# A change to a kernel

A Trainium2 kernel in raw Bass. Each change is traced through the code before it is run; then its result is given, and at the end why.

## The inputs

From the reference program:

~~~python
kernel_name = 'mk_seq_preln_d1_jaxref_r4_537309'
_drawn_inputs = setup_inputs
def setup_inputs(seed: int=0):
    np.random.seed(seed)
    _w = jnp.asarray
    def _L0_attn_setup():
        import jax, jax.numpy as jnp
        import numpy as np
        B, T, E, H = (2, 512, 256, 16)
        D = E // H
        key = jax.random.key(seed)
        k = jax.random.split(key, 6)
        return {'x': jax.random.normal(k[0], (B, T, E), dtype=jnp.float32), 'w_att_val': jax.random.normal(k[1], (H, D, D), dtype=jnp.float32) * (6.0 / D) ** 0.5, 'wv_w': jax.random.normal(k[2], (E, E), dtype=jnp.float32) * E ** (-0.5), 'wv_b': jnp.zeros((E,), dtype=jnp.float32), 'out_w': jax.random.normal(k[3], (E, E), dtype=jnp.float32) * E ** (-0.5), 'out_b': jnp.zeros((E,), dtype=jnp.float32)}
    _L0_attn_in = _L0_attn_setup()
    def _L0_ffn_setup():
        import jax, jax.numpy as jnp
        import numpy as np
        BLOCK = 16
        _GRID = jnp.array([0.0, 0.5, 1.0, 1.5, 2.0, 3.0, 4.0, 6.0], dtype=jnp.float32)
        _MID = jnp.array([0.25, 0.75, 1.25, 1.75, 2.5, 3.5, 5.0], dtype=jnp.float32)
        def fp4_quant_dequant(x):
            shape = x.shape
            xb = x.reshape(shape[:-1] + (shape[-1] // BLOCK, BLOCK))
            scale = jnp.max(jnp.abs(xb), axis=-1, keepdims=True) / 6.0
            scale = jnp.maximum(scale, jnp.float32(1e-12))
            xn = xb / scale
            idx = jnp.searchsorted(_MID, jnp.abs(xn))
            q = _GRID[idx] * jnp.sign(xn) * scale
            return q.reshape(shape)
        def fp4_linear(x, w):
            xq = fp4_quant_dequant(x)
            wq = fp4_quant_dequant(w)
            return jnp.einsum('bsk,nk->bsn', xq, wq)
        key = jax.random.key(seed)
        k1, k2, k3, k4 = jax.random.split(key, 4)
        H, I = (256, 704)
        x = jax.random.normal(k1, (4, 1024, H), dtype=jnp.float32)
        w_gate = jax.random.normal(k2, (I, H), dtype=jnp.float32) * 0.02
        w_up = jax.random.normal(k3, (I, H), dtype=jnp.float32) * 0.02
        w_down = jax.random.normal(k4, (H, I), dtype=jnp.float32) * 0.02
        return {'x': x, 'w_gate': w_gate, 'w_up': w_up, 'w_down': w_down}
    _L0_ffn_in = _L0_ffn_setup()
    _d = {'L0_attn_x': _L0_attn_in['x'], 'L0_attn_w_att_val': _L0_attn_in['w_att_val'], 'L0_attn_wv_w': _L0_attn_in['wv_w'], 'L0_attn_wv_b': _L0_attn_in['wv_b'], 'L0_attn_out_w': _L0_attn_in['out_w'], 'L0_attn_out_b': _L0_attn_in['out_b'], 'L0_ffn_w_gate': _L0_ffn_in['w_gate'], 'L0_ffn_w_up': _L0_ffn_in['w_up'], 'L0_ffn_w_down': _L0_ffn_in['w_down']}
    _x0 = _d['L0_attn_x']
    _d['L0_attn_x'] = jax.random.normal(jax.random.fold_in(jax.random.key(seed), 1), (16, 512, 256), dtype=_x0.dtype)
    del _x0
    return _d
def setup_inputs(seed=0):
    import zlib
    import numpy as np
    out = dict(_drawn_inputs(seed))
    spreads = {'L0_attn_wv_b': (0.0, 0.1), 'L0_attn_out_b': (0.0, 0.1)}
    factors = {}
    for name, (base, spread) in spreads.items():
        noise = np.random.default_rng([zlib.crc32(name.encode()), seed]).standard_normal(out[name].shape)
        drawn = base * np.exp(spread * noise) if base else spread * noise
        out[name] = jnp.asarray(drawn.astype(out[name].dtype))
    for name, factor in factors.items():
        out[name] = (out[name] * factor).astype(out[name].dtype)
    return out
~~~

## The kernel

This version passes the check below. Parts that the changes do not touch are left out, as marked.

~~~python
import concourse.bass as bass
from concourse import mybir
from contextlib import ExitStack
F32 = mybir.dt.float32
F32R = mybir.dt.float32r
ALU = mybir.AluOpType
ACT = mybir.ActivationFunctionType
AX = mybir.AxisListType
P = 128
B, T, E = 16, 512, 256
H, D = 16, 16
I = 704
TT = T // P
TILES = B * TT
HALVES = E // P
HH = H // HALVES
QUAD = 4
QUADS = H // QUAD
# ... lines 19 to 21 left out
VW = 32
KM = 4 * D
# ... lines 24 to 30 left out
def spread(ap, n):
    return ap.unsqueeze(2).broadcast_to([ap.shape[0], ap.shape[1], n])
def blocks(ap):
    return ap.rearrange("p (k n) -> p k n", n=BLK)
def normalized(dve, xn_row, x_row, mean, rstd):
    return dve.tensor_scalar(xn_row.rearrange("p (a d h) -> p a d h", d=D, h=HH),
                             x_row.rearrange("p o (a h d) -> p (o a) d h", d=D, h=HH),
                             mean, rstd, ALU.subtract, ALU.mult)
def wait(eng, semaphore, count):
    if not (isinstance(count, int) and count <= 0):
        eng.wait_ge(semaphore, count)
def rounds(eng, body, first, loop, last, unroll=2):
    for n in range(first, unroll * loop[0]):
# ... lines 44 to 49 left out
def build(nc, x, w_att, wv_w, wv_b, out_w, out_b, w_gate, w_up, w_down, out):
    def dram(name, shape, dt):
        return nc.dram_tensor(name, shape, dt, kind="Internal").ap()
    x_rows = dram("x_rows", [B, HALVES, 4, D, HH, T], F32)
    q_rows = dram("q_rows", [B, HALVES, 2, D, HH, T], F32)
    max_rows = dram("max_rows", [B * QUADS, 2 * QUAD * TT, TT, 32], F32)
# ... lines 56 to 58 left out
    with whole:
        def sb(name, shape, dt=F32, ctx=whole):
            return ctx.enter_context(nc.sbuf_tensor(name, shape, dt))
# ... lines 62 to 64 left out
        splits = sb("splits", [P, 4, HALVES, T], F32R)
# ... lines 66 to 73 left out
        sems = {n: whole.enter_context(nc.semaphore(n)) for n in
# ... lines 75 to 99 left out
def first_block(nc, ctx, x, w_att, wv_w, wv_b, out_w, out_b, w_gate, w_up, w_down,
                xn, splits, v_dense, stats, mean_var, rstd, minus_half, eps, ident, x_all, out_T, out_bias,
                x_rows, q_rows, gate_up_kept, down_kept, sems, qw_high, qw_low, vw_high, vw_low, v_bias):
    def sb(name, shape, dt=F32):
        return ctx.enter_context(nc.sbuf_tensor(name, shape, dt))
    def pb(name, shape):
        return ctx.enter_context(nc.psum_tensor(name, shape, F32))
    def sem(name):
        return ctx.enter_context(nc.semaphore(name))
# ... lines 109 to 126 left out
    turn_bank = [pb(f"turn_bank{k}", [P, 4, P]) for k in range(2)]
    x_bank = [pb(f"x_half{a}", [P, T]) for a in range(HALVES)]
    q_bank = [pb(f"q_half{a}", [P, T]) for a in range(HALVES)]
    v_bank = [pb(f"v_tiles{a}", [P, 2, E]) for a in range(2)]
# ... lines 131 to 135 left out
    x_first, gu_loaded, dn_loaded, vw_loaded, ow_loaded, qw_loaded, bias_loaded, kept = (
        sem(n) for n in ("x_first", "gu_loaded", "dn_loaded", "vw_loaded", "ow_loaded", "qw_loaded",
                         "bias_loaded", "kept"))
    ident_zero, ident_made, qw_zero, consts = sem("ident_zero"), sem("ident_made"), sem("qw_zero"), sem("consts")
    vw_ordered, turned, moved = sem("vw_ordered"), sem("turned"), sem("moved")
    qw_high_done, qw_split, vw_high_done, vw_split = (
        sem(n) for n in ("qw_high_done", "qw_split", "vw_high_done", "vw_split"))
    x_turned, xl_done, q_made, ql_done, v_made, v_done = (
        sem(n) for n in ("x0_turned", "x0_low_done", "q0_made", "q0_low_done", "v0_made", "v0_done"))
    dn_quantized = sem("dn_quantized")
    amax_done, scale_done, inverse_done, units_done, mag_done, shifted, unshifted, quantized = (
        sem(n) for n in ("amax_done", "scale_done", "inverse_done", "units_done", "mag_done", "shifted",
                         "unshifted", "quantized"))
    def chunk(tiles, at, width, first):
        flat = [t[:, :, :].rearrange("p r e -> p (r e)")[:, at:at + width] for t in tiles]
        k = slice((first + at) // BLK, (first + at + width) // BLK)
# ... lines 152 to 154 left out
    CHUNKS.append(chunk((dn, dn_units, dn_mag), 0, HALVES * I, NGU * E))
# ... lines 156 to 160 left out
    for c, (r, n) in enumerate(GU_CHUNKS):
        for a in range(HALVES):
            TURNS.append(([gu[:, k, a * P:(a + 1) * P] for k in range(r, r + n)],
                          gate_up_T[:, a, r * P:(r + n) * P], (quantized, c + 1)))
    for n in range(HALVES):
        TURNS.append(([dn[:, n, at:at + w] for at, w in FK[0:4]], down_T[:, 0:4, n * P:(n + 1) * P],
                      (dn_quantized, 1)))
    for k, (at, w) in enumerate(FK[4:]):
        TURNS.append(([dn[:, n, at:at + w] for n in range(HALVES)], down_T[0:w, 4 + k, :],
                      (dn_quantized, 1)))
    with nc.Block() as block:
        @block.sync
        def _(sp):
# ... lines 174 to 176 left out
            def store(a, dst, rows):
                for k, t in enumerate(rows):
# ... lines 179 to 210 left out
        def _(pool):
# ... lines 212 to 219 left out
            for n in range(HALVES):
                pool.tensor_copy(vw_dh[:, n, :].rearrange("p (a d h) -> p a d h", d=D, h=HH),
                                 vw[:, n, :].rearrange("p (a h d) -> p a d h", d=D, h=HH)).then_inc(vw_ordered, 1)
            pool.wait_ge(consts, 2)
            for d in range(2):
                pool.wait_ge(mv_done, TT * (d + 1))
                wait(pool, xn_done, TT * d)
                pool.tensor_tensor(rstd[:, :], mean_var[:, :, 1], eps[:, :], ALU.add).then_inc(rstd_base, 1)
# ... lines 228 to 233 left out
        def _(act):
            def move(n):
                src, dst, _ = TURNS[n]
                act.wait_ge(turned, n + 1)
                rows = dst.shape[0]
                bank = turn_bank[n % 2][0:rows, 0:len(src), :]
                if len(dst.shape) == 2:
                    bank = bank.rearrange("p n t -> p (n t)")
                elif dst.shape[1] != len(src):
                    bank = bank.rearrange("p (a n) t -> p a (n t)", a=dst.shape[1])
                act.activation(dst, bank, ACT.Copy).then_inc(moved, 1)
# ... lines 245 to 248 left out
            for k in range(HH):
                act.dma_start(qw[k:P:HH, :, k * D:(k + 1) * D], w_att[k:H:HH].rearrange("a d e -> d a e"))\
                   .then_inc(qw_loaded, 16)
            move(0)
            for a in range(HALVES):
                act.wait_ge(x_turned, a + 1)
                act.activation(xh[:, a, :], x_bank[a][:, :], ACT.Copy).then_inc(xh_done, 1)
            magnitude(0)
            for a in range(HALVES):
                act.wait_ge(q_made, a + 1)
                act.activation(qh[:, a, :], q_bank[a][:, :], ACT.Copy, scale=D ** -0.5).then_inc(qh_done, 1)
# ... lines 260 to 305 left out
        def _(dve):
            def statistics(d):
                wait(dve, mv_done, TT * d)
                for s in range(TT):
                    dve.bn_stats(stats[:, s, :], x_all[:, d * TT + s:d * TT + s + 1, :]).then_inc(bn_done, 1)
            def aggregate(d):
                dve.wait_ge(bn_done, TT * (d + 1))
                wait(dve, xn_done, TT * d)
# ... lines 314 to 329 left out
            def invert(c):
                dve.wait_ge(scale_done, c + 1)
                dve.reciprocal(CHUNKS[c][4], CHUNKS[c][3]).then_inc(inverse_done, 1)
# ... lines 333 to 346 left out
            def low_q(a):
                dve.wait_ge(qh_done, a + 1)
                dve.scalar_tensor_tensor(out=ql[:, a, :], in0=q_bank[a][:, :], scalar=D ** -0.5,
# ... lines 350 to 357 left out
            turned_cols = [qw[:, a, :].rearrange("p (h e) -> p e h", e=D) for a in range(HALVES)]
# ... lines 359 to 391 left out
            for a in range(2):
                dve.wait_ge(v_made, a + 1)
                dve.tensor_tensor(v_dense[:, 2 * a:2 * a + 2, :], v_bank[a][:, :, :],
                                  v_bias[:, :].unsqueeze(1).broadcast_to([P, 2, E]), ALU.add).then_inc(v_done, 1)
# ... lines 396 to 411 left out
def attention_block(nc, ctx, x, max_rows, xn, splits, v_dense, stats, mean_var, rstd, minus_half, eps, ident,
                    x_all, out_T, out_bias, x_rows, q_rows, gate_up_kept, down_kept, sems,
                    qw_high, qw_low, vw_high, vw_low, v_bias):
    def sb(name, shape, dt=F32):
        return ctx.enter_context(nc.sbuf_tensor(name, shape, dt))
    def pb(name, shape):
        return ctx.enter_context(nc.psum_tensor(name, shape, F32))
    def sem(name):
        return ctx.enter_context(nc.semaphore(name))
    q_stack = [sb(f"q_stack{g}", [P, PAIRS, T], F32R) for g in range(QUADS)]
    x_stack = [sb(f"x_stack{g}", [P, PAIRS, T], F32R) for g in range(QUADS)]
    max_stack = [sb(f"max_stack{u}", [P, PAIRS, T], F32R) for u in range(2)]
    max_ones = sb("max_ones", [P, 1, P], F32R)
    x_mid = sb("x_mid", [P, E])
    one = sb("one", [P, 1])
    raw = [sb(f"raw_{n}", [P, T]) for n in "xq"]
    xh, xl, qh, ql = (splits[:, k] for k in range(4))
# ... lines 429 to 443 stand in the diff
        sems[n] for n in ("bn_done", "mv_done", "rstd_base", "rstd_done", "xn_done", "xh_done",
                          "qh_done"))
    stored = [sems[f"stored{a}"] for a in range(HALVES)]
    x_loaded, ffn_loaded = sem("x_loaded"), sem("ffn_loaded")
    STACK = ROWS * 3 * 16
    pool_set, v_spread = sem("pool_set"), sem("v_spread")
    x_low, q_low, x_centred = sem("x_low"), sem("q_low"), sem("x_centred")
# ... lines 451 to 463 stand in the diff
    BY_ACT = [kind for kind in ALL if kind[0] in "xq" or kind[:4] == "turn"]
    BY_DVE = [kind for kind in ALL if kind not in BY_ACT]
    TILES_IN_RING = []
# ... lines 467 to 476 stand in the diff
        return ring[AT[tile] % len(ring)]
    def stands(kind, b):
        if not isinstance(b, int):
            return True
        if b < 0 or b > B:
            return False
        return {0: kind not in FINISH, B - 1: kind not in PREPARE,
                B: kind in FINISH}.get(b, True)
    def use(kind, b, kinds=ALL):
        order = [k for k in kinds if stands(k, b)]
        if isinstance(b, int):
            before = sum(stands(k, n) for n in range(b) for k in kinds)
        else:
            before = len(kinds) * b - sum(k in FINISH for k in kinds)
        return before + order.index(kind)
    def uses_before(b, kinds):
        if isinstance(b, int):
            return sum(stands(k, n) for n in range(b) for k in kinds)
        return len(kinds) * b - sum(k in FINISH for k in kinds)
    def in_ring(tile, b):
        if tile is None:
            return False
        if isinstance(tile, str):
            return stands(tile, b)
# ... lines 501 to 516 stand in the diff
            n, c, probe = AT[tile], b, b if isinstance(b, int) else 2
            while True:
                n -= len(ring)
                if n < 0:
                    n, c, probe = n + len(TILES_IN_RING), c - 1, probe - 1
                if isinstance(b, int) and c < -1:
                    break
                if in_ring(TILES_IN_RING[n], c):
                    semaphore, count = emptied(TILES_IN_RING[n], c)
                    size = emptied(TILES_IN_RING[n], probe)[1]
                    if semaphore not in counts or size > sample[semaphore]:
                        counts[semaphore], sample[semaphore] = count, size
                    break
        return list(counts.items())
    def prepared(c):
# ... lines 532 to 541 stand in the diff
        return 2 * (place % ROWS) + place // ROWS
    def row_tile(tile, m):
        return tile[KM * m:KM * m + KM, :, :]
    with nc.Block() as block:
        @block.gpsimd
        def _(pool):
            def fill(n, at, value):
                wait(pool, pool_set, n)
                pool.memset(at, value).then_inc(pool_set, 1)
                return n + 1
            def set_up():
                n = 0
# ... lines 554 to 559 left out
                for k in range(QUADS):
                    n = fill(n, v[k][:, :, :, D:VW], 0.0)
                for k in range(QUADS):
                    n = fill(n, v[k][:, :, :, D:D + 1], 1.0)
                return n
            def deviation(d):
                pool.wait_ge(mv_done, TT * (d + 1))
                wait(pool, xn_done, TT * d)
                pool.tensor_tensor(rstd[:, :], mean_var[:, :, 1], eps[:, :], ALU.add).then_inc(rstd_base, 1)
                pool.wait_ge(rstd_base, d + 1)
                pool.tensor_tensor(rstd[:, :], rstd[:, :], minus_half[:, :], ALU.pow).then_inc(rstd_done, 1)
            def split_maxima(i, g, start):
                u, n = g % 2, QUAD * TT
                pool.wait_ge(m_used, n * (i + 1))
                if not start:
                    pool.wait_ge(m_turned, i - 1)
                pool.tensor_tensor(max_cols[u][:, 0:n].bitcast(F32R), neg_max[u][:, :],
                                   one[:, :].broadcast_to([P, n]), ALU.mult).then_inc(m_split, 1)
                pool.wait_ge(m_split, i + 1)
                pool.tensor_tensor(max_cols[u][:, n:2 * n].bitcast(F32R), neg_max[u][:, :],
                                   max_cols[u][:, 0:n], ALU.subtract).then_inc(m_low, 1)
            def ready_values(b, g, first):
                i = QUADS * b + g
                if not first:
                    pool.wait_ge(sum_used, uses_before(b, BY_DVE))
                pool.wait_ge(xn_done, TT * (b + 1))
                if not first:
                    pool.wait_ge(pv_done, 2 * (i - QUADS) + 2)
                at = x_all[:, bass.ds(i, 1), :].rearrange("p o e -> p (o e)")
# ... lines 589 to 599 stand in the diff
                    (raw[0], xh, xl, xh_done, x_low) if kind[0] == "x" else
                    (raw[1], qh, ql, qh_done, q_low))
                pool.wait_ge(kept_used, use(kind, b, BY_ACT) + 1)
                pool.wait_ge(stored[a], STORES * (b + 1))
                pool.tensor_tensor(high[:, a, :], at[:, :], one[:, :].broadcast_to([P, T]), ALU.mult).then_inc(high_done, 1)
                pool.wait_ge(high_done, HALVES * (b + 1) + a + 1)
                pool.tensor_tensor(low[:, a, :], at[:, :], high[:, a, :].bitcast(F32), ALU.subtract)\
                    .then_inc(low_done, 1)
            def normalize(d, s):
                if s == 0:
                    pool.wait_ge(rstd_done, d + 1)
                    pool.wait_ge(misc_ready, use("x1", d - 2) + 1)
                else:
                    pool.wait_ge(xn_done, TT * d + s)
                pool.tensor_tensor(x_mid[:, :], x_all[:, bass.ds(d * TT + s, 1), :].rearrange("p o e -> p (o e)"),
                                   mean_var[:, s, 0:1].broadcast_to([P, E]), ALU.subtract).then_inc(x_centred, 1)
                pool.wait_ge(x_centred, TT * (d - 2) + s + 1)
                pool.tensor_tensor(xn[:, s, :].rearrange("p (a d h) -> p a d h", d=D, h=HH),
                                   x_mid[:, :].rearrange("p (a h d) -> p a d h", d=D, h=HH),
                                   rstd[:, s:s + 1].unsqueeze(2).unsqueeze(3).broadcast_to([P, HALVES, D, HH]),
                                   ALU.mult).then_inc(xn_done, 1)
            def batch(b):
                first = isinstance(b, int) and b == 0
                last = isinstance(b, int) and b == B - 1
                for g in range(QUADS):
                    for j in range(TT):
                        for task in POOL_STEP.get((g, j), ()):
                            if task == "maxima":
                                if not (last and g == 3):
# ... lines 629 to 637 stand in the diff
                            elif task[:6] == "normal":
                                if prepared(b + 2):
                                    normalize(b + 2, int(task[6]))
                            elif prepared(b + 1):
                                split(task, b)
            pool.wait_ge(pool_set, set_up())
            split_maxima(0, 0, True)
            batch(0)
            with pool.Fori(1, B - 2) as b:
# ... lines 647 to 653 stand in the diff
                a, h0 = g * QUAD // HH, g * QUAD % HH
                sp.wait_ge(stored[a], STORES * (b + 1))
                for m in range(ROWS):
                    h = h0 + PAIRS * m
                    src = x_rows[bass.ds(b, 1), a, :, :, h:h + PAIRS, :]
                    sp.dma_start(row_tile(x_stack[g], m).bitcast(F32),
                                 src.rearrange("o k d h t -> (o k d) h t")).then_inc(stack_loaded[g], 16)
                    src = q_rows[bass.ds(b, 1), a, :, :, h:h + PAIRS, :]
                    for k in range(2):
                        sp.dma_start(row_tile(q_stack[g], m)[2 * D * k:2 * D * k + 2 * D, :, :].bitcast(F32),
                                     src.rearrange("o k d h t -> (o k d) h t")).then_inc(stack_loaded[g], 16)
            def store(c, a, dst, name, rows):
                sp.wait_ge(x_low if name[0] == "x" else q_low, HALVES * (c - 1) + a + 1)
                for k, t in enumerate(rows):
# ... lines 668 to 672 left out
            def batch(b):
                last = isinstance(b, int) and b == B - 1
                for g in range(QUADS):
                    i = QUADS * b + g
                    if not last:
                        if g % 2 == 0:
                            store_half(b + 1, g // 2)
                        sp.wait_ge(s_ready, QUAD * TT * (i + 1))
# ... lines 681 to 684 left out
            with sp.Fori(1, B - 2) as b:
                batch(b)
            batch(B - 2)
            sp.wait_ge(sum_used, use("v1", B - 2, BY_DVE) + 1)
# ... lines 689 to 692 left out
            batch(B - 1)
            sp.wait_ge(ffn_loaded, 16 * (1 + len(FK)))
        @block.tensor
        def _(pe):
            def max_scores(b, g, n):
# ... lines 698 to 702 left out
                for semaphore, count in room(tiles, b):
                    pe.wait_ge(semaphore, count)
                for m in range(ROWS):
                    pe.matmul(bank(tiles[m])[:, :], row_tile(q_stack[q], m)[:, p, s * P:(s + 1) * P],
                              row_tile(x_stack[q], m)[:, p, :], start=True, stop=True).then_inc(m_ready, 1)
            def key_scores(i, g, j, p, start):
                if not (start and j == 0):
                    pe.wait_ge(p_ready, QUAD * (TT * i + j - 1) + ROWS * p + ROWS)
                for m in range(ROWS):
                    pe.matmul(scores[ROWS * p + m][:, :], row_tile(x_stack[g], m)[:, p, j * P:(j + 1) * P],
                              row_tile(q_stack[g], m)[:, p, :], start=True, stop=False)
                for m in range(ROWS):
                    pe.matmul(scores[ROWS * p + m][:, :], row_tile(max_ones, m)[:, 0, :],
# ... lines 716 to 733 stand in the diff
                if kind[0] == "x":
                    pe.wait_ge(xn_done, TT * (c + 1))
                    for s in range(TT):
                        m = pe.transpose(out[:, s * P:(s + 1) * P], xn[:, s, a * P:(a + 1) * P], ident[:, :])
                elif kind[0] == "q":
                    pe.wait_ge(x_low, HALVES * (c - 1) + a + 1)
                    terms = [(qw_low, xl), (qw_low, xh), (qw_high, xl), (qw_high, xh)]
                    for k, (w, xs) in enumerate(terms):
                        m = pe.matmul(out[:, :], w[:, a, :], xs[:, a, :], start=(k == 0),
                                      stop=(k == len(terms) - 1))
                else:
                    pe.wait_ge(x_low, HALVES * c)
                    for half in range(2):
                        s = 2 * a + half
                        terms = [(xs, w, n) for xs, w in ((xl, vw_low), (xl, vw_high), (xh, vw_low), (xh, vw_high))
                                 for n in range(HALVES)]
                        for k, (xs, w, n) in enumerate(terms):
                            m = pe.matmul(out[:, half * E:(half + 1) * E], xs[:, n, s * P:(s + 1) * P], w[:, n, :],
                                          start=(k == 0), stop=(k == len(terms) - 1))
                m.then_inc(misc_ready, 1)
# ... lines 754 to 760 stand in the diff
                elif kind[:4] == "turn":
                    if a == 0:
                        pe.wait_ge(sum_used, uses_before(b, BY_DVE))
                    else:
                        pe.wait_ge(sum_used, use("rows3", b, BY_DVE) + 1)
                    for s in range(TT):
                        m = pe.transpose(out[:, s * P:(s + 1) * P], o_rows[:, s, a * P:(a + 1) * P],
                                         ident[:, :])
                else:
                    pe.wait_ge(kept_used, use("turn1", b, BY_ACT) + 1)
                    for half in range(2):
                        t = 2 * a + half
# ... lines 773 to 776 left out
            def other(kind, b):
                for semaphore, count in room([kind], b):
                    pe.wait_ge(semaphore, count)
# ... lines 780 to 783 left out
            def quad(b, g, first, last):
                i = QUADS * b + g
                start = first and g == 0
                ahead = not (last and g >= 2)
                for j in range(TT):
# ... lines 789 to 800 left out
                    for kind in IN_STEP.get((g, j), ()):
                        if stands(kind, b):
                            other(kind, b)
            def batch(b):
                for g in range(QUADS):
                    quad(b, g, isinstance(b, int) and b == 0, isinstance(b, int) and b == B - 1)
# ... lines 807 to 811 left out
            with pe.Fori(1, B - 2) as b:
                batch(b)
            batch(B - 2)
            batch(B - 1)
            weigh_values(B, 0, True)
            for kind in [kind for kind in ALL if kind in FINISH]:
                other(kind, B)
        @block.scalar
        def _(act):
            def exponentials(i, j, start):
                for k in range(QUAD):
                    act.wait_ge(s_ready, QUAD * (TT * i + j) + k + 1)
# ... lines 824 to 836 stand in the diff
            def keep(kind, c):
                a = int(kind[1])
                act.wait_ge(misc_ready, use(kind, c - 1) + 1)
                if kind[0] == "x":
                    wait(act, x_low, HALVES * (c - 1) + a)
                    act.activation(raw[0][:, :], bank(kind)[:, :], ACT.Copy).then_inc(kept_used, 1)
                else:
                    wait(act, q_low, HALVES * (c - 1) + a)
                    act.activation(raw[1][:, :], bank(kind)[:, :], ACT.Copy, scale=D ** -0.5).then_inc(kept_used, 1)
            def quad(b, g, first, last):
                i = QUADS * b + g
# ... lines 848 to 856 stand in the diff
                        if stands(kind, b) and kind[0] in "xq":
                            keep(kind, b + 1)
                    if j == 0 and not (last and g == 3):
                        store_maxima(i + 1, (g + 1) % QUADS)
                    if j == 1 and not (last and g == 3):
                        load_maxima(i + 1, (g + 1) % QUADS)
            def store_maxima(i, g):
                act.wait_ge(m_turned, i + 1)
                act.dma_start(max_rows[bass.ds(i, 1)].rearrange("o c r t -> (o r) c t"), max_turned[g % 2][:, :])\
                   .then_inc(max_stored, 16)
            def load_maxima(i, g):
                act.wait_ge(max_stored, 16 * (i + 1))
                if isinstance(i, int) and i < 2:
                    act.wait_ge(pool_set, ZEROED)
                rows = max_rows[bass.ds(i, 1)].rearrange("o (l h s) r t -> (o l) h (s r t)", l=2, h=QUAD)
                for m in range(ROWS):
                    act.dma_start(max_stack[g % 2][KM * m:KM * m + 2, :, :].bitcast(F32),
                                  rows[:, PAIRS * m:PAIRS * m + PAIRS, :]).then_inc(max_loaded[g], 16)
            def load_x(c):
                act.dma_start(x_all[:, bass.ds(TT * c, TT), :],
                             x[bass.ds(c, 1)].rearrange("o (s p) e -> p (o s) e", p=P)).then_inc(x_loaded, 16)
            def batch(b):
                if prepared(b + 2):
                    load_x(b + 2)
                for g in range(QUADS):
                    quad(b, g, isinstance(b, int) and b == 0, isinstance(b, int) and b == B - 1)
            store_maxima(0, 0)
            load_maxima(0, 0)
            batch(0)
            with act.Fori(1, B - 2) as b:
# ... lines 887 to 893 stand in the diff
        def _(dve):
            def reduce_max(i, g, k):
                n, m = divmod(k, ROWS)
                p, s = divmod(n, TT)
                at = TT * (PAIRS * m + p) + s
                tile = bank(("max", (g - 2) % QUADS, k))
                dve.wait_ge(m_ready, QUAD * TT * i + k + 1)
                dve.tensor_reduce(neg_max[g % 2][:, at:at + 1], tile[:, :],
                                  AX.X, ALU.max, negate=True).then_inc(m_used, 1)
            def turn_maxima(i, g, start):
                dve.wait_ge(m_low, i + 1)
                if not start:
                    dve.wait_ge(max_stored, 16 * (i - 1))
                dve.transpose(max_turned[g % 2][:, :], max_cols[g % 2][:, :]).then_inc(m_turned, 1)
            def statistics(d, tiles):
                wait(dve, mv_done, TT * d)
# ... lines 910 to 912 left out
            def aggregate_waits(d):
                dve.wait_ge(bn_done, TT * (d + 1))
                wait(dve, xn_done, TT * d)
            def aggregate():
                for s in range(TT):
                    dve.bn_aggr(mean_var[:, s, :], stats[:, s, :]).then_inc(mv_done, 1)
            def keep_values(kind, c):
                a = int(kind[1])
                dve.wait_ge(misc_ready, use(kind, c - 1) + 1)
                wait(dve, v_spread, QUADS * c)
                dve.tensor_tensor(v_dense[:, 2 * a:2 * a + 2, :], bank(kind)[:, :].rearrange("p (s e) -> p s e", e=E),
                                  v_bias[:, :].unsqueeze(1).broadcast_to([P, 2, E]), ALU.add)\
                   .then_inc(sum_used, 1)
            def weigh_rows(kind, b):
# ... lines 927 to 937 stand in the diff
                dve.wait_ge(bias_added, TT * b)
                at = x_all[:, bass.ds(TT * (b - 1) + 2 * int(kind[4]), 2), :]
                dve.tensor_tensor(at, bank(kind)[:, :].rearrange("p (s e) -> p s e", e=E), at, ALU.add)\
                   .then_inc(sum_used, 1)
            def other(kind, b):
                if kind[0] == "v":
                    keep_values(kind, b + 1)
                elif kind[:4] == "rows":
                    weigh_rows(kind, b)
                elif kind[:4] == "proj":
                    add_residual(kind, b)
            def quad(b, g, first, last):
# ... lines 950 to 953 left out
                for j in range(TT):
                    for s in range(TT):
# ... lines 956 to 959 left out
                        if j == 0 and s == 3 and turning:
                            turn_maxima(i + 1, (g + 1) % QUADS, first and g == 0)
                        if s == 2 and norm and (g, j) == AGGREGATE:
                            aggregate()
                    for kind in IN_STEP.get((g, j), ()):
# ... lines 965 to 968 left out
            def batch(b):
                for g in range(QUADS):
                    quad(b, g, isinstance(b, int) and b == 0, isinstance(b, int) and b == B - 1)
            for g in range(2):
                for k in range(QUAD * TT):
# ... lines 974 to 977 left out
            with dve.Fori(1, B - 2) as b:
                batch(b)
            batch(B - 2)
            batch(B - 1)
            for kind in ("rows3", "proj0", "proj1"):
                other(kind, B)
def ffn_block(nc, ctx, x_all, ident, minus_half, eps, gate_up_T, down_T, out):
    def sb(name, shape, dt=F32):
        return ctx.enter_context(nc.sbuf_tensor(name, shape, dt))
    def pb(name, shape):
        return ctx.enter_context(nc.psum_tensor(name, shape, F32))
    def sem(name):
        return ctx.enter_context(nc.semaphore(name))
# ... lines 991 to 1000 left out
    gu_bank = [pb(f"gu_bank{c}", [P, CH]) for c in range(4)]
    x_bank = pb("x_bank", [P, HALVES, P])
    h_bank = [pb(f"h_bank{k}", [P, 4, P]) for k in range(2)]
    y_bank = pb("y_bank", [P, E])
    f_bn, f_mv, f_base, f_rstd, f_xn = (sem(n) for n in ("f_bn", "f_mv", "f_base", "f_rstd", "f_xn"))
    x_step, x_mag_done, x_quantized = sem("x_step"), sem("x_mag_done"), sem("x_quantized")
    h_step, h_mag_done, h_quantized = sem("h_step"), sem("h_mag_done"), sem("h_quantized")
    x_turned, x_moved, gu_made, gate_done, h_made, h_turned, h_moved, y_made, y_added = (
        sem(n) for n in ("f_x_turned", "f_x_moved", "gu_made", "gate_done", "h_made", "h_turned",
                         "h_moved", "y_made", "y_added"))
    stored = sem("y_stored")
    MOVES = 3
    S = 6
# ... lines 1014 to 1016 left out
    with nc.Block() as block:
        @block.gpsimd
        def _(pool):
            def deviation(n, u):
                pool.wait_ge(f_mv, n + 1)
                wait(pool, f_xn, n - 1)
                pool.tensor_tensor(rstd[u][:, :], mean_var[u][:, 1:2], eps[:, 0:1], ALU.add)\
# ... lines 1024 to 1027 left out
            def scale_back(n, level, scale, out, step, freed, freed_by, done):
                pool.wait_ge(step, S * (n + 1))
                wait(pool, freed, freed_by)
                pool.tensor_tensor(blocks(out), blocks(level), spread(scale, BLK), ALU.mult).then_inc(done, 1)
            def body(n, u):
                if exists(n + 4):
                    deviation(n + 4, u)
# ... lines 1035 to 1042 left out
        def _(dve):
            def amax(n, src, scale, step, freed):
                wait(dve, freed, n - 1)
# ... lines 1046 to 1050 left out
            def invert(n, scale, inverse, step):
                dve.wait_ge(step, S * n + 2)
                dve.reciprocal(inverse, scale).then_inc(step, 1)
# ... lines 1054 to 1066 left out
            def body(n, u):
# ... lines 1068 to 1071 left out
                for k in range(2):
                    if k == 1 and has_x:
                        dve.wait_ge(f_rstd, m + 1)
                        wait(dve, x_step, S * (m - 1) - 2)
# ... lines 1076 to 1078 left out
                    if has_h:
                        dve.wait_ge(gu_made, 4 * n + 3 + k)
                        dve.wait_ge(gate_done, 2 * n + k + 1)
                        wait(dve, h_step, S * (n - 1) - 2)
# ... lines 1083 to 1102 left out
                if has_stats:
                    wait(dve, f_mv, n + 3)
                    dve.bn_stats(stats[u][:, :], x_all[:, bass.ds(n + 4, 1), :]).then_inc(f_bn, 1)
                if exists(n - 2):
                    dve.wait_ge(y_made, n - 1)
                    at = x_all[:, bass.ds(n - 2, 1), :].rearrange("p o e -> p (o e)")
                    dve.tensor_tensor(at, y_bank[:, :], at, ALU.add).then_inc(y_added, 1)
# ... lines 1110 to 1125 left out
        def _(act):
# ... lines 1127 to 1129 left out
            def body(n, u):
                if exists(n - 1):
                    for k in range(2):
# ... lines 1133 to 1135 left out
                        a = act.activation(h_T[1 - u][:, 4 * k:4 * k + full, :], h_bank[k][:, 0:full, :],
                                           ACT.Copy)
                        a.then_inc(h_moved, 1)
                        if full < len(slices):
                            w = slices[-1][1]
                            act.activation(h_T[1 - u][0:w, 4 * k + full, :], h_bank[k][0:w, full, :],
                                           ACT.Copy).then_inc(h_moved, 1)
                for k in range(2):
                    if exists(n + 1):
                        act.wait_ge(gu_made, 4 * (n + 1) + k + 1)
                        if k == 0:
                            wait(act, h_made, 2 * n)
# ... lines 1148 to 1152 left out
                if exists(n + 2):
                    act.wait_ge(x_turned, n + 3)
                    act.activation(x_T[u][:, :, :], x_bank[:, :, :], ACT.Copy).then_inc(x_moved, 1)
            rounds(act, body, *ROUNDS)
        @block.tensor
        def _(pe):
            def turn_x(n, u):
                pe.wait_ge(x_quantized, n + 1)
                wait(pe, x_moved, n)
# ... lines 1162 to 1164 left out
            def gate_up(n, u):
                pe.wait_ge(x_moved, n + 1)
                for c in range(4):
                    if c < 2:
                        wait(pe, gate_done, 2 * (n - 1) + c + 1)
                    else:
                        wait(pe, h_made, 2 * (n - 1) + c - 1)
# ... lines 1172 to 1175 left out
            def turn_h(n, u):
                pe.wait_ge(h_quantized, n + 1)
                for k in range(2):
                    wait(pe, h_moved, MOVES * (n - 1) + (1 if k == 0 else MOVES))
# ... lines 1180 to 1182 left out
            def down(n, u):
                wait(pe, y_added, n)
# ... lines 1185 to 1201 left out
        def _(sp):
            rows = out.rearrange("b (s p) e -> p (b s) e", p=P)
            with sp.Fori(0, TILES) as n:
                sp.wait_ge(y_added, n + 1)
                sp.dma_start(rows[:, bass.ds(n, 1), :], x_all[:, bass.ds(n, 1), :]).then_inc(stored, 16)
# ... lines 1207 to 1210 left out
def kernel(**inputs):
# ... lines 1212 to 1217 left out
    for name in _INS:
        a = _np.ascontiguousarray(inputs[name])
        arrays[f"in_{name}_dram"] = a
        args.append(nc.dram_tensor(f"in_{name}_dram", a.shape, _mybir.dt.from_np(a.dtype), kind="ExternalInput").ap())
    for i, (shape, dtype) in enumerate(_OUTS):
        dt = _mybir.dt.from_np(_np.dtype(dtype))
        args.append(nc.dram_tensor(f"out_{i}_dram", shape, dt, kind="ExternalOutput").ap())
# ... lines 1225 to 1228 left out
~~~

## The check

Each version is built for the chip and then run in the instruction-level simulator with its race detector on. The run must end, and the outputs must be finite and agree with the reference within bounds. A version can fail by a data race, a semaphore race, a deadlock, NaN or inf, wrong values, a read of memory that it has not written, or a refusal by the build. The simulator fills memory that was never written with NaN and refuses most reads of bytes that still belong to an earlier tile. The race detector takes semaphore waits and drains, with what follows from them, as order. Queue order serves between TensorE's matmuls and transposes, except in the row-tile case below; on another engine it does not order a compute instruction's write after an earlier compute instruction's read, whatever the distance. It also counts as data races, when nothing orders them, two engines on one PSUM bank and 32-partition quadrant, reads included; two matmuls from different row tiles of one tiling mode into one bank and quadrant; and two Pool instructions in which different Q7 cores both read or both write the same 16 partitions, the cores being counted from each operand's start partition. A wait on an engine's compute instruction covers its earlier compute instructions. Most reads of SBUF or PSUM bytes last written under another tensor's name are refused, padding included.

## Change 1, to the kernel above

~~~diff
--- before.py
+++ after.py
@@ -429,15 +429,15 @@
     v = [sb(f"v_quad{g}", [P, TT, QUAD, VW]) for g in range(QUADS)]
     probs = [sb(f"probs{j}", [P, QUAD, T]) for j in range(TT)]
     pv_rows = [sb(f"pv_rows{u}", [P, T]) for u in range(2)]
-    pv_more = sb("pv_more", [P, T])
     o_rows = sb("o_rows", [P, TT, E])
     o_T = [sb(f"o_T{a}", [P, T]) for a in range(HALVES)]
     neg_max = [sb(f"neg_max{u}", [P, QUAD * TT]) for u in range(2)]
     max_cols = [sb(f"max_cols{u}", [P, 2 * QUAD * TT]) for u in range(2)]
     max_turned = [sb(f"max_turned{u}", [P, 2 * QUAD * TT]) for u in range(2)]
-    recip = sb("recip", [P, TT, QUAD])
+    recip = [sb(f"recip{u}", [P, TT, QUAD]) for u in range(2)]
     scores = [pb(f"scores{k}", [P, T]) for k in range(QUAD)]
-    ring = [pb(f"ring{k}", [P, T]) for k in range(4)]
+    ring = [pb(f"ring{k}", [P, T]) for k in range(3)]
+    pv = pb("pv", [P, T])
     stack_loaded = [sem(f"stack_loaded{g}") for g in range(QUADS)]
     max_loaded = [sem(f"max_loaded{g}") for g in range(QUADS)]
     bn_done, mv_done, rstd_base, rstd_done, xn_done, xh_done, qh_done = (
@@ -451,13 +451,13 @@
     bias_added, max_stored = sem("bias_added"), sem("max_stored")
     m_ready, m_used, m_split, m_low, m_turned = (
         sem(n) for n in ("m_ready", "m_used", "m_split", "m_low", "m_turned"))
-    s_ready, p_ready, pv_done, pv_begun, pv_ended, pv_summed = (
-        sem(n) for n in ("s_ready", "p_ready", "pv_done", "pv_begun", "pv_ended", "pv_summed"))
+    s_ready, p_ready, pv_done, pv_saved = (
+        sem(n) for n in ("s_ready", "p_ready", "pv_done", "pv_saved"))
     misc_ready, kept_used, sum_used, recip_done = (
         sem(n) for n in ("misc_ready", "kept_used", "sum_used", "recip_done"))
     LAST = B * QUADS - 1
     IN_STEP = {(0, 1): ("x0", "rows3"), (0, 3): ("q0", "x1", "turn0"), (1, 1): ("rows0",), (1, 3): ("v0", "turn1"),
-               (2, 1): ("q1", "rows1"), (2, 3): ("proj0",), (3, 1): ("v1",), (3, 3): ("rows2", "proj1")}
+               (2, 1): ("q1", "rows1"), (2, 3): ("proj0",), (3, 1): ("v1",), (3, 3): ("proj1", "rows2")}
     ALL = [kind for kinds in IN_STEP.values() for kind in kinds]
     PREPARE = ("x0", "q0", "x1", "q1", "v0", "v1")
     FINISH = ("rows3", "turn0", "turn1", "proj0", "proj1")
@@ -467,10 +467,7 @@
     for g in range(QUADS):
         for j in range(TT):
             TILES_IN_RING += [("max", g, QUAD * j + k) for k in range(QUAD)]
-            if j % 2 == 0:
-                TILES_IN_RING.append(("pv", g, j // 2))
-            else:
-                TILES_IN_RING += IN_STEP[g, j]
+            TILES_IN_RING += IN_STEP.get((g, j), ())
     TILES_IN_RING += [None] * (-len(TILES_IN_RING) % len(ring))
     AT = {tile: n for n, tile in enumerate(TILES_IN_RING) if tile}
     def bank(tile):
@@ -501,16 +498,12 @@
         if not isinstance(b, int):
             return True
         kind, g, n = tile
-        if kind == "max":
-            return 0 <= QUADS * b + g + 2 < B * QUADS and (b >= 0 or g >= 2)
-        return 0 <= QUADS * b + g + n - 1 < B * QUADS and (b < B or n == 0)
+        return 0 <= QUADS * b + g + 2 < B * QUADS and (b >= 0 or g >= 2)
     def emptied(tile, b):
         if isinstance(tile, str):
             return (kept_used, use(tile, b, BY_ACT) + 1) if tile in BY_ACT else (sum_used, use(tile, b, BY_DVE) + 1)
         kind, g, n = tile
-        if kind == "max":
-            return m_used, QUAD * TT * (QUADS * b + g + 2) + n + 1
-        return (pv_begun, QUADS * b + g + 1) if n == 1 else (pv_ended, QUADS * b + g)
+        return m_used, QUAD * TT * (QUADS * b + g + 2) + n + 1
     def room(tiles, b):
         counts, sample = {}, {}
         for tile in tiles:
@@ -532,10 +525,10 @@
         return not isinstance(c, int) or c < B
     STATS = [(1, 0), (1, 1), (1, 2), (2, 0)]
     AGGREGATE = (2, 1)
-    POOL_STEP = {(0, 0): ("maxima", "values0", "halves", "x0"), (0, 1): ("values1",), (0, 3): ("values2",),
-                 (1, 0): ("maxima", "q0", "values3"), (1, 1): ("halves", "x1"), (2, 0): ("maxima",),
-                 (2, 1): ("halves",), (2, 2): ("deviation",), (2, 3): ("q1",), (3, 0): ("maxima", "normal0"),
-                 (3, 1): ("halves", "normal1"), (3, 2): ("normal2",), (3, 3): ("normal3",)}
+    POOL_STEP = {(0, 0): ("maxima", "values0", "x0"), (0, 1): ("values1",), (0, 3): ("values2",),
+                 (1, 0): ("maxima", "q0", "values3"), (1, 1): ("x1",), (2, 0): ("maxima",),
+                 (2, 2): ("deviation",), (2, 3): ("q1",), (3, 0): ("maxima", "normal0"),
+                 (3, 1): ("normal1",), (3, 2): ("normal2",), (3, 3): ("normal3",)}
     ZEROED = 2
     POOL_SET = ZEROED + 2 + ROWS + 2 * QUADS
     def head_of(place):
@@ -589,11 +582,6 @@
                 pool.tensor_tensor(at, at, out_bias[:, :], ALU.add).then_inc(bias_added, 1)
                 pool.tensor_copy(v[g][:, :, :, 0:D], v_dense[:, :, g * QUAD * D:(g + 1) * QUAD * D]
                                  .rearrange("p s (h d) -> p s h d", d=D)).then_inc(v_spread, 1)
-            def add_halves(i, g):
-                pool.wait_ge(pv_begun, i + 1)
-                pool.wait_ge(pv_ended, i + 1)
-                pool.tensor_tensor(pv_rows[g % 2][:, :], pv_more[:, :], pv_rows[g % 2][:, :], ALU.add)\
-                    .then_inc(pv_summed, 1)
             def split(kind, b):
                 a = int(kind[1])
                 at, high, low, high_done, low_done = (
@@ -629,9 +617,6 @@
                                     split_maxima(QUADS * b + g + 1, (g + 1) % QUADS, first and g == 0)
                             elif task[:6] == "values":
                                 ready_values(b, int(task[6]), first)
-                            elif task == "halves":
-                                if not (first and g == 0):
-                                    add_halves(QUADS * b + g - 1, (g - 1) % QUADS)
                             elif task == "deviation":
                                 if prepared(b + 2):
                                     deviation(b + 2)
@@ -647,7 +632,6 @@
                 batch(b)
             batch(B - 2)
             batch(B - 1)
-            add_halves(LAST, QUADS - 1)
         @block.sync
         def _(sp):
             def load_stacks(b, g):
@@ -716,18 +700,16 @@
                               row_tile(max_stack[g % 2], m)[:, p, :], start=False, stop=True).then_inc(s_ready, 1)
             def weigh_values(b, g, second):
                 i, q = (QUADS * b + g - 1, (g - 1) % QUADS) if second else (QUADS * b + g, g)
-                tile = ("pv", g, 0 if second else 1)
                 steps = (2, 3) if second else (0, 1)
-                for semaphore, count in room([tile], b):
-                    pe.wait_ge(semaphore, count)
                 if not second:
+                    wait(pe, pv_saved, i)
                     pe.wait_ge(v_spread, i + 1)
                 for j in steps:
                     pe.wait_ge(p_ready, QUAD * (TT * i + j + 1))
                     for k in range(QUAD):
                         h = head_of(k)
-                        m = pe.matmul(bank(tile)[VW * h:VW * h + VW, :], v[q][:, j, h, :], probs[j][:, k, :],
-                                      start=(j == steps[0]), stop=(j == steps[1]))
+                        m = pe.matmul(pv[VW * h:VW * h + VW, :], v[q][:, j, h, :], probs[j][:, k, :],
+                                      start=(j == 0), stop=(j == TT - 1))
                 m.then_inc(pv_done, 1)
             def prepare(kind, c):
                 a, out = int(kind[1]), bank(kind)
@@ -754,7 +736,7 @@
             def finish(kind, b):
                 out, a = bank(kind), int(kind[4])
                 if kind[:4] == "rows":
-                    pe.wait_ge(pv_summed, QUADS * (b - (a == 3)) + a + 1)
+                    pe.wait_ge(pv_saved, QUADS * (b - (a == 3)) + a + 1)
                     for s in range(TT):
                         m = pe.transpose(out[:, s * P:(s + 1) * P], pv_rows[a % 2][:, s * P:(s + 1) * P],
                                          ident[:, :])
@@ -824,13 +806,9 @@
                     if k == 0 and j % 2 == 0 and not start:
                         act.wait_ge(pv_done, 2 * (i - 1) + 1 + j // 2)
                     act.activation(probs[j][:, k, :], scores[k][:, :], ACT.Exp).then_inc(p_ready, 1)
-            def end_half(i, g):
+            def keep_weighed(i, g):
                 act.wait_ge(pv_done, 2 * i + 2)
-                wait(act, pv_summed, i)
-                act.activation(pv_more[:, :], bank(("pv", (g + 1) % QUADS, 0))[:, :], ACT.Copy).then_inc(pv_ended, 1)
-            def begin_half(i, g):
-                act.wait_ge(pv_done, 2 * i + 1)
-                act.activation(pv_rows[g % 2][:, :], bank(("pv", g, 1))[:, :], ACT.Copy).then_inc(pv_begun, 1)
+                act.activation(pv_rows[g % 2][:, :], pv[:, :], ACT.Copy).then_inc(pv_saved, 1)
             def turn(kind, b):
                 act.wait_ge(misc_ready, use(kind, b) + 1)
                 act.activation(o_T[int(kind[4])][:, :], bank(kind)[:, :], ACT.Copy).then_inc(kept_used, 1)
@@ -848,9 +826,7 @@
                 for j in range(TT):
                     exponentials(i, j, first and g == 0)
                     if j == 0 and not (first and g == 0):
-                        end_half(i - 1, (g - 1) % QUADS)
-                    if j == 2:
-                        begin_half(i, g)
+                        keep_weighed(i - 1, (g - 1) % QUADS)
                     for kind in IN_STEP.get((g, j), ()):
                         if stands(kind, b) and kind[:4] == "turn":
                             turn(kind, b)
@@ -887,7 +863,7 @@
                 batch(b)
             batch(B - 2)
             batch(B - 1)
-            end_half(LAST, QUADS - 1)
+            keep_weighed(LAST, QUADS - 1)
             turn("turn0", B)
             turn("turn1", B)
         @block.vector
@@ -927,11 +903,11 @@
                 g = int(kind[4])
                 rows = bank(kind)[:, :].rearrange("p (s h c) -> p s h c", h=QUAD, c=VW)
                 dve.wait_ge(misc_ready, use(kind, b) + 1)
-                dve.reciprocal(recip[:, :, :], rows[:, :, :, D]).then_inc(recip_done, 1)
+                dve.reciprocal(recip[g % 2][:, :, :], rows[:, :, :, D]).then_inc(recip_done, 1)
                 dve.wait_ge(recip_done, QUADS * (b - (g == 3)) + g + 1)
                 dst = o_rows[:, :, g * QUAD * D:(g + 1) * QUAD * D].rearrange("p s (h d) -> p s h d", d=D)
                 dve.tensor_tensor(dst, rows[:, :, :, 0:D],
-                                  recip[:, :, :].unsqueeze(3).broadcast_to([P, TT, QUAD, D]),
+                                  recip[g % 2][:, :, :].unsqueeze(3).broadcast_to([P, TT, QUAD, D]),
                                   ALU.mult).then_inc(sum_used, 1)
             def add_residual(kind, b):
                 dve.wait_ge(misc_ready, use(kind, b) + 1)
~~~

### Trace

1. Hunks in order.
- Allocations: `pv_more` goes; `recip` becomes two; `ring` has 3 PSUM banks; a fixed bank `pv` appears.
- Semaphores: `pv_begun`, `pv_ended`, `pv_summed` go; `pv_saved` comes. `IN_STEP[(3,3)]` becomes proj1, rows2.
- `TILES_IN_RING`, `in_ring`, `emptied`: pv tiles leave.
- `POOL_STEP`, `add_halves` and its calls: Pool no longer adds halves.
- `weigh_values`: no `room`, one accumulation over four j in `pv`, and `wait(pe, pv_saved, i)`.
- `finish`: rows wait on `pv_saved`.
- ACT: `keep_weighed` replaces `end_half` and `begin_half`.
- DVE: `recip[g % 2]`.

2. Space. PSUM is 4 scores + 3 ring + 1 pv = 8 banks of 2 KiB, exactly 16 KiB. SBUF loses 2 KiB of `pv_more` and gains 64 bytes.

3. Is the accumulation in `pv` sound? Head h writes partitions 32h to 32h+31 and only j=0 has start. The Trainium skill's PSUM page says start clears the bank on the quadrants the matmul writes, so head 1's start leaves head 0's bits alone. For j=1,2,3 the bits are set and each adds. The four heads cover all 128 partitions, so `pv[:, :]` is fully written. K is 128, so there is no row tiling.

4. Can PE overwrite `pv` while ACT reads it? The first half of quad i waits `pv_saved` >= i, that is, copies 0 to i-1. For i=0 nothing is awaited and nothing was read. For i=1 the count is 1. The second half follows on PE with no reader, since `keep_weighed(i)` waits `pv_done` >= 2i+2. For 63 that is 128, met by `weigh_values(B, 0, True)`. Both directions are ordered.

5. Is `pv_rows[i % 2]` still being transposed when `keep_weighed(i)` overwrites it? Its last readers are the rows of i-2. The latest placed is rows2 (i-2 = 4b+2), in quad 4b+3, step 3. PE issues the second half of i = 4b+4 in quad 4b+5, later on the same queue, and ACT waits for it. Rows of i wait `pv_saved` >= i+1; rows3 at B needs 64, which the last `keep_weighed` supplies.

6. Can these waits deadlock? ACT in quad i runs `exponentials(i, 0)`, which needs `pv_done` 2i-1, then `keep_weighed(i-1)`, which needs 2i. The second half of i-1 needs only p_ready of quad i-1. PE's first half of i then needs that copy and p_ready for j=0,1. No cycle shows. The calls around PE lines 789 to 800 are left out; `end_half` sat at the same ACT place with the same `pv_done` wait, so the dependency there has not grown.

7. Ring layout. There are 64 max tiles and 14 kinds, 78 in all, divisible by 3, so no padding. Positions: x0 8, rows3 9, q0 18, x1 19, turn0 20, rows0 29, v0 38, turn1 39, q1 48, rows1 49, proj0 58, v1 67, proj1 76, rows2 77.

8. Does reuse after three tiles mix row tiles? For even n, max tile n uses row tile 0 and n+3 uses row tile 1, in the same bank where no other kind lies between. `room` makes PE wait `m_used` of tile n, after DVE has read it. The two matmuls of one call have adjacent positions, hence different banks.

9. Does reuse after three stall? x0's bank is wanted by position 11, in step (0,2); ACT empties x0 after `exponentials(i, 1)`. q0 and x1 are wanted at (1,0) and emptied in ACT's step (0,3). v0 and turn1 are wanted at (2,0) and emptied in step (1,3). Each emptier comes from an earlier step than the tile that wants its bank, and DVE consumes in ring order. Closed, with max tiles issued in step order as AT implies.

10. The wrap at b=1 in the Fori is the suspicious count. Position 1 wraps to proj1 at batch 0, which never stands; the true occupant is max 73. With ROWS = 2 (128 / KM), the call covers tiles 0 and 1, and tile 0 waits `m_used` through 75, which covers 73. Position 2 wraps to rows2 at batch 0: the symbolic count is 8*0 - 3 + 7 + 1 = 5. Batch 0 really has rows0, v0, rows1, v1, rows2, so 5 is exact. The swap makes it so; the former order would give 4.

11. Ends. At b=-1 only max g=2,3 stand, and the walk back skips the rest. At B-1 the max tiles of g>=2 vanish: proj0 walks 55, 52, 49 to rows1; proj1 reaches proj0; rows2 reaches max 35. At B rows3 reaches turn1 (39), turn0 reaches rows2, turn1 reaches rows3, proj0 reaches proj1 of B-1, proj1 reaches proj0. The tail order on DVE and ACT satisfies all of them.

12. `recip` on DVE: a reciprocal two rows later overwrites what a multiply read, and DVE queue order does not count.
- rows0 after the former rows2: turn0 on PE waits `uses_before(b, BY_DVE)`, which covers it, before rows0's misc_ready.
- rows1 after rows3: turn1 waits rows3's `sum_used`.
- rows2 after rows0: max 32 reuses bank 2 and waits rows0. At B-1, g=1 gives quad 63, so it stands.
- rows3 after rows1: max 52 waits rows1. At B-1 it is gone, but proj0 there waits rows1 (step 11).

The `recip_done` count still follows quad order.

13. Did `pv_summed` order anything else? `neg_max` is guarded by `m_low` in `turn_maxima`, `max_cols` by `m_turned`, `v` by `pv_done`, `xn` by misc_ready of x1, raw by `x_low` and `q_low`. None ran through the removed Pool add.

14. The swap of proj1 and rows2: o_T is rewritten by turn0 only after misc_ready, later on PE than proj1. o_rows columns of rows2 were read by turn1 at (1,3), earlier. PE, DVE and `use` share the one order.

15. Weighing: no fault was found. The riskiest new access is the `recip[1]` overwrite at rows3 of B, closed by proj0's `room` wait on rows1; next is the b=1 wrap, closed by the count 5 and the pair's `m_used`. What remains is the unseen PE step order. The forecast is a pass.

Verdict before the run: it passes the check (chance of passing: 86 in 100).

### Result

The version passed the check. It also gave the right result on a Trainium2 chip.

## Why change 1 passed

A near version failed with a data race:

~~~text
PsumBankConflict: PSUM bank conflict (core 0): PE WRITE(ring1) and the earlier DVE READ(ring1) both use PSUM bank 5, partitions 0-31, and nothing orders them: the earlier instruction is DVE instruction #177 and engine PE is only synchronized with DVE instructions through #176.
Prior Instruction I-4570 : DVE Reciprocal wait:S[misc_ready]>=9 out=[dt.float32@recip_set:[[16, 128], [1, 16]]] in=[dt.float32@ring1_set+16:[[512, 128], [32, 16]]]  update:S[recip_done]++1
[cut]
~~~

From that version to this one:

~~~diff
--- before.py
+++ after.py
@@ -435,5 +435,5 @@
     max_cols = [sb(f"max_cols{u}", [P, 2 * QUAD * TT]) for u in range(2)]
     max_turned = [sb(f"max_turned{u}", [P, 2 * QUAD * TT]) for u in range(2)]
-    recip = sb("recip", [P, TT, QUAD])
+    recip = [sb(f"recip{u}", [P, TT, QUAD]) for u in range(2)]
     scores = [pb(f"scores{k}", [P, T]) for k in range(QUAD)]
     ring = [pb(f"ring{k}", [P, T]) for k in range(3)]
@@ -458,5 +458,5 @@
     LAST = B * QUADS - 1
     IN_STEP = {(0, 1): ("x0", "rows3"), (0, 3): ("q0", "x1", "turn0"), (1, 1): ("rows0",), (1, 3): ("v0", "turn1"),
-               (2, 1): ("q1", "rows1"), (2, 3): ("proj0",), (3, 1): ("v1",), (3, 3): ("rows2", "proj1")}
+               (2, 1): ("q1", "rows1"), (2, 3): ("proj0",), (3, 1): ("v1",), (3, 3): ("proj1", "rows2")}
     ALL = [kind for kinds in IN_STEP.values() for kind in kinds]
     PREPARE = ("x0", "q0", "x1", "q1", "v0", "v1")
@@ -904,9 +904,9 @@
                 rows = bank(kind)[:, :].rearrange("p (s h c) -> p s h c", h=QUAD, c=VW)
                 dve.wait_ge(misc_ready, use(kind, b) + 1)
-                dve.reciprocal(recip[:, :, :], rows[:, :, :, D]).then_inc(recip_done, 1)
+                dve.reciprocal(recip[g % 2][:, :, :], rows[:, :, :, D]).then_inc(recip_done, 1)
                 dve.wait_ge(recip_done, QUADS * (b - (g == 3)) + g + 1)
                 dst = o_rows[:, :, g * QUAD * D:(g + 1) * QUAD * D].rearrange("p s (h d) -> p s h d", d=D)
                 dve.tensor_tensor(dst, rows[:, :, :, 0:D],
-                                  recip[:, :, :].unsqueeze(3).broadcast_to([P, TT, QUAD, D]),
+                                  recip[g % 2][:, :, :].unsqueeze(3).broadcast_to([P, TT, QUAD, D]),
                                   ALU.mult).then_inc(sum_used, 1)
             def add_residual(kind, b):
~~~

The riskiest place is the reuse of `ring` at the first Fori trip, b = 1. There `emptied` uses the symbolic count `len(kinds) * b - sum(k in FINISH for k in kinds)`, which takes the loop's earlier batches as full except for three FINISH uses missing overall. Batch 0 lacks rows3, proj0 and proj1.

In the near version rows2 stood at position 76 (ring1), before proj1. Max tile 1 wraps to it and waits for `sum_used` 0 - 3 + 6 + 1 = 4. Batch 0 really empties rows0, v0, rows1, v1, rows2, so rows2 is the fifth. PE could write ring1 while rows2 was still read. The message's Reciprocal waits for `misc_ready` >= 9, which is rows2 of batch 0, the ninth use there. PE knew DVE only through #176, likely the reduce of max tile 75.

With `"proj1", "rows2"` rows2 is at 77 (ring2), index 7 and count 5: exact. Position 76 is then empty in batch 0. Max tile 1's true predecessor in ring1 is tile 73, covered by the pair's wait for `m_used` of 75.

The counts are the code's rule. The conflict rule is the message's and agrees with the PSUM page: two engines on one bank and quadrant collide.

The trace in hindsight. The forecast was right. Step 10 decided it: "the former order would give 4" is precisely the near version's fault, and 5 recounts as exact.

Step 9 overreaches with "Each emptier comes from an earlier step": position 15 (a max tile) and q0 at 18 share step (0,3), and max tiles 0 and 3 share step (0,0). The pass settles that this causes no deadlock.

Step 10's pairing of tiles 0 and 1 rests partly on the left-out lines that form `tiles`; ROWS = 2 was derived. Step 9 assumed the issue order of max tiles and step 6 left PE lines unread; the result settles both doubts.

The ring walks in step 11 and the totals 78, 128 and 64 recount correctly.

To carry over. When tiles in a shared ring are reordered or its size changes, recompute the symbolic wait count at the first loop trip against the uses that the peeled first batch really makes. The symbolic count subtracts every use that is absent there, so a tile that stands before an absent one, as rows2 stood before proj1, is waited for one use too early.
